# A change to a kernel

A Trainium2 kernel in raw Bass. Each change is traced through the code before it is run; then its result is given, and at the end why.

## The inputs

From the reference program:

~~~python
kernel_name = 'mk_gps_d2_gnn_r8_344d21'
~~~

The reference program's inputs, by name, type and shape:

~~~text
x: float32 [1250, 1024]
src: int32 [21250]
dst: int32 [21250]
L0_gnn_rms_w: float32 [1024]
L0_gnn_W_down: float32 [1024, 256]
L0_gnn_Wl: float32 [256, 256]
L0_gnn_Wr: float32 [256, 256]
L0_gnn_att: float32 [4, 64]
L0_gnn_W_up: float32 [256, 1024]
L0_mix_Wq: float32 [1024, 1024]
L0_mix_bq: float32 [1024]
L0_mix_Wk: float32 [1024, 1024]
L0_mix_bk: float32 [1024]
L0_mix_Wv: float32 [1024, 1024]
L0_mix_bv: float32 [1024]
L0_mix_Wo: float32 [1024, 1024]
L0_mix_bo: float32 [1024]
L0_ffn_gate_w: float32 [1024, 8]
L0_ffn_w1: float32 [8, 1024, 512]
L0_ffn_w2: float32 [8, 512, 1024]
L1_gnn_W_self0: float32 [1024, 1024]
L1_gnn_W_neigh0: float32 [1024, 1024]
L1_gnn_b0: float32 [1024]
L1_gnn_W_self1: float32 [1024, 1024]
L1_gnn_W_neigh1: float32 [1024, 1024]
L1_gnn_b1: float32 [1024]
L1_mix_w_qkv: float32 [1024, 3072]
L1_mix_w_o: float32 [1024, 1024]
L1_ffn_Wg: float32 [1024, 8]
L1_ffn_W1: float32 [8, 1024, 256]
L1_ffn_W2: float32 [8, 256, 1024]
~~~

## The kernel

This version passes the check below. Parts that the changes do not touch are left out, as marked.

~~~python
import math
import concourse.bass as bass
from concourse import mybir
from contextlib import ExitStack
F32 = mybir.dt.float32
F32R = mybir.dt.float32r
BF16 = mybir.dt.bfloat16
F16 = mybir.dt.float16
I32 = mybir.dt.int32
U32 = mybir.dt.uint32
ALU = mybir.AluOpType
ACT = mybir.ActivationFunctionType
AX = mybir.AxisListType
N = 1250
D = 1024
P = 128
R = 125
T = N // R
KD = D // P
CHUNKS = [(0, 418), (418, 416), (834, 416)]
SLAB = 256
# ... lines 22 to 27 stand in the diff
    def __call__(self, ins):
        self.count += 1
        ins.then_inc(self.sem, 1)
        self.eng.wait_ge(self.sem, self.base + self.count)
class Phase:
    def __init__(self, nc, name):
        self.nc, self.name, self.ctx, self.held = nc, name, ExitStack(), []
# ... lines 35 to 41 left out
    def sb(self, name, shape, dt):
        return self.ctx.enter_context(self.nc.sbuf_tensor(f"{self.name}_{name}", shape, dt))
    def ps(self, name, shape, dt=F32):
        return self.ctx.enter_context(self.nc.psum_tensor(f"{self.name}_{name}", shape, dt))
    def sem(self, name):
        self.held.append(self.nc.alloc_semaphore(f"{self.name}_{name}"))
# ... lines 48 to 76 stand in the diff
        dev = ph.sb("dev", [R, 2, 2], F32)
        rstd = ph.sb("rstd", [R, 2, 1], F32)
# ... lines 79 to 81 left out
        s_x = ph.sems("x_in", 2)
        s_var, s_dev, s_y = ph.sem("var"), ph.sem("dev"), ph.sem("y")
        s_tr, s_hi, s_lo = ph.sem("tr"), ph.sem("hi"), ph.sem("lo")
        s_out = ph.sems("out", 2)
# ... lines 86 to 106 stand in the diff
                if dst is not None:
                    for h in range(2):
                        sp.wait_ge(s_out[h], 16 * (T // 2) + 16)
            @block.vector
            def _(dve):
                dve.sem_inc(s_lo, 1)
                with dve.Fori(0, T // 2) as i:
                    link = Link(dve, s_link, 2 * 6 * i)
                    if normalize:
# ... lines 116 to 122 stand in the diff
                            dve.tensor_scalar(dev[:, h, 0:1], mv[:, h, 1:2], 1e-5, None, ALU.add).then_inc(s_var, 1)
                            dve.wait_ge(s_dev, 2 * i + h + 1)
                            link(dve.reciprocal(rstd[:, h, :], dev[:, h, 1:2]))
                            link(dve.tensor_scalar(dev[:, h, 1:2], rstd[:, h, :], rstd[:, h, :], dev[:, h, 0:1],
                                                   ALU.mult, ALU.mult))
                            link(dve.tensor_scalar(dev[:, h, 1:2], dev[:, h, 1:2], -0.5, 1.5, ALU.mult, ALU.add))
                            link(dve.tensor_tensor(rstd[:, h, :], rstd[:, h, :], dev[:, h, 1:2], ALU.mult))
                            dve.wait_ge(s_tr, 2 * i + 1)
                            if dst is not None:
# ... lines 132 to 138 stand in the diff
                        for b in range(2):
                            cols = slice(4 * b, 4 * b + 4)
                            at = bass.ds(2 * R * i + R * h, R)
# ... lines 142 to 144 left out
                        ins.then_inc(s_lo, 1)
                if rms is not None:
                    dve.wait_ge(s_sq, T + 1)
                    dve.tensor_scalar(rms[:, :], sumsq[:, :], 1.0 / D, 1e-6, ALU.mult, ALU.add).then_inc(s_rms, 1)
# ... lines 149 to 152 left out
            def _(act):
                act.sem_inc(s_sq, 1)
                with act.Fori(0, T // 2) as i:
# ... lines 156 to 159 left out
                    for h in range(2):
                        if rms is not None:
                            act.wait_ge(s_y, 2 * i + h + 1)
                            act.wait_ge(s_sq, 2 * i + h + 1)
                            act.activation(square[:, :], y[:, h, :], ACT.Square,
                                           accum_out=sumsq[:, bass.ds(2 * i + h, 1)]).then_inc(s_sq, 1)
                        act.wait_ge(s_tr, 2 * i + h + 2)
                        for b in range(2):
                            ins = act.activation(act_hi[:, 4 * b:4 * b + 4, bass.ds(2 * R * i + R * h, R)],
                                                 pt[h][:, b, 0:4 * R].rearrange("p (k r) -> p k r", k=4), ACT.Copy)
                        ins.then_inc(s_hi, 1)
# ... lines 171 to 180 stand in the diff
                        else:
# ... lines 182 to 190 stand in the diff
EDGES = 21250
# ... lines 192 to 197 left out
PAIRS = ET // 2
KH = HID // P
XW = HD + 2
def mm3(pe, out, lhs, rhs, first, last):
# ... lines 202 to 221 stand in the diff
        units = [(m, c) for m in range(KH) for c in range(len(CHUNKS))]
# ... lines 223 to 236 stand in the diff
                        sp.dma_start(x[t * R:(t + 1) * R, :], out[:, t % 2, j * HID:(j + 1) * HID]) \
                            .then_inc(s_st[t % 2], 16)
                for h in range(2):
                    sp.wait_ge(s_st[h], 32 * T // 2)
            @block.vector
            def _(dve):
                dve.wait_ge(s_w, 32)
                for k in range(KD):
                    dve.tensor_scalar(wd[:, k, :], wd[:, k, :], gain[:, k:k + 1], None, ALU.mult).then_inc(s_gain, 1)
# ... lines 246 to 270 left out
            def _(act):
                act.wait_ge(s_gain, KD)
                act.activation(wd_hi[:, :, :], wd[:, :, :], ACT.Copy).then_inc(s_whi, 1)
                act.wait_ge(s_wlr, 32)
                act.activation(wlr_hi[:, :, :], wlr[:, :, :], ACT.Copy).then_inc(s_whi, 1)
                for u, (m, c) in enumerate(units):
                    o, n = CHUNKS[c]
                    act.wait_ge(s_mm, u + 1)
                    act.activation(d_hi[:, m, o:o + n], bank[u % 4][:, 0:n], ACT.Copy).then_inc(s_hi, 1)
# ... lines 280 to 302 left out
    def __init__(self, ph, src, dst, att, xl, xr, scores, loops, filled):
        self.src, self.dst, self.att, self.xl, self.xr = src, dst, att, xl, xr
        self.scores, self.loops, self.filled = scores, loops, filled
        self.idx = ph.sb("idx", [R, 3, ET], I32)
        self.idf = ph.sb("idf", [R, 2, ET], F32)
        self.now = ph.sb("now", [R, 2 * RING, 3, EB], I32)
        self.gl = ph.sb("gl", [R, RING, EB, HID], F32)
        self.gr = ph.sb("gr", [R, RING, EB, HID], F32)
        self.attb = ph.sb("attb", [R, HID], F32)
        self.e = ph.sb("e", [R, RING, EB, HEADS], F32)
        self.s_idx, self.s_att = ph.sem("idx"), ph.sem("att")
        self.s_now, self.s_e, self.s_sc = ph.sem("now"), ph.sem("e"), ph.sem("sc")
        self.s_g, self.s_link, self.s_turn = ph.sems("g", RING), ph.sem("link"), ph.sem("turn")
# ... lines 316 to 326 left out
        link = Link(dve, self.s_link)
# ... lines 328 to 375 left out
    def __init__(self, edges, dve, g):
        self.edges, self.dve, self.g = edges, dve, g
        self.u = 0 if g is not None else MIX_BATCHES
# ... lines 379 to 384 left out
        link = Link(dve, e.s_link, 3 * b + 3)
# ... lines 386 to 400 left out
        rows = ph.sb("rows", [PAIRS, 2, 2 * R], F32)
# ... lines 402 to 409 left out
        pair = ph.sb("pair", [T, PAIRS], F32)
        out_of = ph.sb("out_of", [T, 2, PAIRS], F32)
        before = ph.sb("before", [T, T], F32)
# ... lines 413 to 425 left out
        s_rows, s_f, s_tr, s_ends = ph.sem("rows"), ph.sem("f"), ph.sem("tr"), ph.sem("ends")
        s_iota, s_link, s_lim, s_pl = ph.sem("iota"), ph.sem("link"), ph.sem("lim"), ph.sem("pl")
# ... lines 428 to 430 left out
        s_at, s_sb, s_st = ph.sem("at"), ph.sem("sb"), ph.sem("st")
# ... lines 432 to 437 left out
            def _(sp):
                for j, a in enumerate((src, dst)):
                    sp.dma_start(rows_i[:, j, :], a.rearrange("(q e) -> q e", e=2 * R)).then_inc(s_rows, 16)
                for t in range(T):
                    sp.wait_ge(s_sb, t + 1)
                    sp.dma_start(at.rearrange("b p d -> p b d")[:, :, t * R:(t + 1) * R], a_tr[:, :, :]) \
                        .then_inc(s_st, 16)
                sp.wait_ge(s_st, 16 * T)
            @block.gpsimd
            def _(pool):
                pool.iota(tile_i[:, :], [[0, 1]], base=0, channel_multiplier=R).then_inc(s_iota, 1)
                pool.iota(pair_i[:, :], [[1, PAIRS]], base=0, channel_multiplier=0).then_inc(s_iota, 1)
                pool.iota(node_i[:, :], [[1, N]], base=0, channel_multiplier=0).then_inc(s_iota, 1)
                pool.memset(before[:, :], 1.0).then_inc(s_const, 1)
                pool.memset(ones[:, :], 1.0).then_inc(s_const, 1)
                pool.memset(nil[:, :], 0.0).then_inc(s_nil, 1)
                pool.wait_ge(s_const, 2)
                pool.affine_select(out=before[:, :], in_=before[:, :], compare_op=ALU.is_gt, fill=0.0,
                                   base=0, pattern=[[1, T]], channel_multiplier=-1).then_inc(s_const, 1)
# ... lines 457 to 522 left out
            def _(act):
                for t in range(T):
                    act.wait_ge(s_a, t + 1)
                    if t:
                        act.wait_ge(s_sb, t)
                    for c, (o, n) in enumerate(CHUNKS):
                        ins = act.activation(a_sb[:, o:o + n], pa[:, c, 0:n], ACT.Copy)
                    ins.then_inc(s_cp, 1)
# ... lines 531 to 573 left out
def gat_phase(nc, scores, at, xl, ident, w_up, bias, part, dst):
    with Phase(nc, "gat") as ph:
# ... lines 576 to 587 left out
        rows_sb = ph.sb("rows", [R, 2, D], F32)
# ... lines 589 to 591 left out
        s_x, s_one = ph.sem("x"), ph.sem("one")
        s_sc, s_cnt, s_loop, s_top = ph.sems("sc", 2), ph.sems("cnt", 2), ph.sem("loop"), ph.sem("top")
        s_p, s_pt, s_w, s_o = ph.sem("p"), ph.sem("pt"), ph.sem("w"), ph.sem("o")
        s_res, s_rt, s_hi, s_lo, s_link = ph.sem("res"), ph.sem("rt"), ph.sem("hi"), ph.sem("lo"), ph.sem("link")
        s_raw, s_uhi, s_ulo, s_bias = ph.sem("raw"), ph.sem("uhi"), ph.sem("ulo"), ph.sem("bias")
        s_rows, s_biased, s_up, s_add, s_st = ph.sems("rows", 2), ph.sem("biased"), ph.sem("up"), ph.sem("add"), ph.sems("st", 2)
# ... lines 598 to 602 left out
        with nc.Block() as block:
# ... lines 604 to 631 left out
            def _(pool):
                pool.memset(vals[:, :, :, HD:XW], 1.0).then_inc(s_one, 1)
                pool.wait_ge(s_bias, 16)
                for t in range(T):
                    pool.wait_ge(s_rows[t % 2], 16 * (t // 2 + 1))
                    pool.tensor_tensor(rows_sb[:, t % 2, :], rows_sb[:, t % 2, :], bb[:, :], ALU.add).then_inc(s_biased, 1)
# ... lines 638 to 698 left out
            def _(pe):
# ... lines 700 to 711 left out
                with pe.Fori(0, T // 2) as i:
                    for h in range(2):
# ... lines 714 to 728 left out
                        pe.wait_ge(s_lo, t + 2)
# ... lines 730 to 734 left out
PAIR = 2 * HD
SLABS = D // PAIR
MHEADS = D // HD
# ... lines 738 to 750 stand in the diff
        raw = ph.sb("raw", [P, 3 * D], F32)
        w_kv = [ph.sb(f"wkv_{s}", [P, KD, 2 * PAIR], F32R) for s in ("hi", "lo")]
        w_q = [ph.sb(f"wq_{s}", [P, KD, PAIR], F32R) for s in ("hi", "lo")]
        kv = [ph.sb(f"kv_{s}", [R, T, W3], F32R) for s in ("hi", "lo")]
# ... lines 755 to 763 left out
        if has_y:
            bias_q = ph.sb("bias_q", [P, SLABS], F32)
            bias_now = ph.sb("bias_now", [P, 2], F32)
            bias_kv = ph.sb("bias_kv", [R, 2 * PAIR], F32)
        bank = [ph.ps(f"bank{b}", [P, BANK]) for b in range(4)]
        pkv = ph.ps("pkv", [P, BANK])
        den = ph.ps("den", [MHEADS, NC, BANK])
        s_raw, s_bias, s_bq = ph.sems("raw", 3), ph.sem("bias"), ph.sem("bq")
        s_kv, s_q, s_n, s_w, s_pair = (ph.sem(x) for x in ("kv", "q", "n", "w", "pair"))
        s_exp, s_hi, s_whi, s_num, s_shi = (ph.sem(x) for x in ("exp", "hi", "whi", "num", "shi"))
        s_y, s_val, s_lo, s_wlo, s_sum, s_slo = (ph.sem(x) for x in ("y", "val", "lo", "wlo", "sum", "slo"))
        s_neg = ph.sem("neg")
# ... lines 776 to 782 stand in the diff
        def num_at(g, n):
            return NC * g + NC + n
# ... lines 785 to 807 left out
        with nc.Block() as block:
            @block.sync
            def _(sp):
                def load(g):
                    cols = slice(g * PAIR, (g + 1) * PAIR)
                    for j, m in enumerate((wk, wv, wq)):
                        if flip:
                            if g:
                                sp.wait_ge(s_w, w_at(g - 1, 2 * j + 2))
                            sp.dma_start(raw[:, j * D:(j + 1) * D], m[cols, :]).then_inc(s_raw[j], 16)
                            continue
                        if g and j != 1:
                            sp.wait_ge(s_wlo, w_at(g - 1, 4 if j == 0 else 6))
                        to = raw[:, 2 * D:].rearrange("p (k n) -> p k n", n=PAIR) if j == 2 else \
                            raw[:, 0:2 * D].rearrange("p (k n) -> p k n", n=2 * PAIR)[:, :, j * PAIR:(j + 1) * PAIR]
                        sp.dma_start(to, m[:, cols].rearrange("(k p) n -> p k n", p=P)).then_inc(s_raw[j], 16)
# ... lines 824 to 834 left out
                if has_y:
                    sp.dma_start(bias_q[:, :], biases[0].rearrange("(k p) -> p k", p=P),
                                 allow_slow_non_contiguous=True).then_inc(s_bq, 16)
# ... lines 838 to 850 left out
            def _(pool):
                pool.memset(nil[:, :], 0.0).then_inc(s_nil, 1)
                pool.memset(one[:, :], 1.0).then_inc(s_one, 1)
                pool.memset(sums_f[:, :], 0.0).then_inc(s_zero, 1)
                if edges is not None:
                    edges.gpsimd(pool, 0, MIX_BATCHES)
            @block.vector
            def _(dve):
# ... lines 859 to 866 stand in the diff
                        u, (p, n) = unit(kind, j), width(kind, j)
                        n = PAIR if kind == "kv" else n
                        dve.wait_ge(s_exp, NU * g + u + 1)
# ... lines 870 to 872 left out
                        else:
                            dve.wait_ge(s_lo, lo_at(g, max(u - 2, 0)))
# ... lines 875 to 881 left out
                    elif kind == "pair":
# ... lines 883 to 885 left out
                        for a in range(2):
                            rows = slice(HD * a, HD * a + HD)
                            dve.tensor_copy(sums_f[rows, rows], pkv[rows, rows])
                        dve.wait_ge(s_col, g + 1)
                        for a in range(2):
                            rows = slice(HD * a, HD * a + HD)
# ... lines 892 to 894 left out
                def finish(g, kind, j):
                    if kind in ("kv", "q"):
# ... lines 897 to 905 left out
                        else:
                            dve.tensor_tensor(kv[1][:, j, 0:PAIR], y[0:R, u % 3, 0:PAIR],
                                              kv[0][:, j, 0:PAIR].bitcast(F32), ALU.subtract)
                            dve.tensor_tensor(kv[1][:, j, PAIR:n], bank[at[kind, j][0]][0:R, PAIR:n],
                                              kv[0][:, j, PAIR:n].bitcast(F32), ALU.subtract).then_inc(s_lo, 1)
# ... lines 911 to 914 left out
                def weights(count, c, b):
                    dve.wait_ge(s_whi, count)
                    hi, lo = w_part(c)
# ... lines 918 to 931 stand in the diff
                            middle(g, *seq[i - 1])
# ... lines 933 to 936 left out
                dve.sem_inc(s_val, NU)
                dve.sem_inc(s_lo, NU)
                dve.sem_inc(s_slo, 1)
# ... lines 940 to 947 left out
                at = {}
# ... lines 949 to 951 left out
                at = banks(steps)
                with dve.Fori(0, SLABS - 1) as g:
                    slab(g, steps)
                at = banks(last_steps)
# ... lines 956 to 967 left out
            def _(act):
# ... lines 969 to 1023 left out
                def slab(g, seq):
                    for i in range(len(seq) + 1):
                        late = i < len(seq) and seq[i][0] == "n"
                        if i < len(seq) and not late:
                            start(g, *seq[i])
                        if i >= 1:
                            finish(g, *seq[i - 1])
                        if late:
                            start(g, *seq[i])
# ... lines 1033 to 1035 left out
                at = {}
                for c in range(WCHUNKS):
                    weights(c + 1, c, c % 4)
                at = banks(steps)
                with act.Fori(0, SLABS - 1) as g:
                    slab(g, steps)
                at = banks(last_steps)
                slab(SLABS - 1, last_steps)
                act.wait_ge(s_z, 2)
                act.activation(z[0][:, :], z_f[:, :], ACT.Copy).then_inc(s_zhi, 1)
            @block.tensor
            def _(pe):
                def free(g, before):
                    if before is None:
                        return
                    kind, j = before
# ... lines 1052 to 1060 stand in the diff
                        pe.wait_ge(s_num, num_at(g, j + 1))
                def transpose(c, b):
# ... lines 1063 to 1066 left out
                    ins.then_inc(s_w, 1)
                def slab(g, seq, at):
                    pe.wait_ge(s_wlo, w_at(g, WCHUNKS))
                    pe.wait_ge(s_num, num_at(g, 0))
                    for kind, j in seq:
# ... lines 1072 to 1075 left out
                        if kind == "kv":
                            rows = slice(j * R, (j + 1) * R)
# ... lines 1078 to 1087 left out
                        elif kind == "w" and flip:
                            if j % 2 == 0:
# ... lines 1090 to 1096 stand in the diff
                            ins.then_inc(s_pair, 1)
                        elif kind == "n":
                            o, n = CHUNKS[j]
                            if j == 0:
                                pe.wait_ge(s_slo, g + 2)
                                pe.wait_ge(s_lo, lo_at(g, NU))
# ... lines 1103 to 1118 left out
                slab(SLABS - 1, last_steps, banks(last_steps))
                for j, (o, n) in enumerate(CHUNKS):
                    ins = pe.matmul(den[:, j, 0:n], nil[:, 0:MHEADS], nil[:, 0:n], start=False, stop=True)
# ... lines 1122 to 1129 stand in the diff
        w = [[ph.sb(f"w{h}_{s}", [P, KD, SLAB], F32R) for s in ("hi", "lo")] for h in range(2)]
# ... lines 1131 to 1137 stand in the diff
        def chunk(c, h):
            if flip:
                i, half = c // 2, c % 2
# ... lines 1141 to 1144 left out
        with nc.Block() as block:
            @block.sync
            def _(sp):
                def slab(g):
                    cols = slice(g * SLAB, (g + 1) * SLAB)
# ... lines 1150 to 1154 left out
                    if flip:
                        sp.dma_start(raw[:, :].rearrange("p (i k) -> p i k", i=2),
                                     wo[cols, :].rearrange("(i p) k -> p i k", p=P)).then_inc(s_raw, 16)
                    else:
                        sp.dma_start(raw[:, :].rearrange("p (k n) -> p k n", n=SLAB),
                                     wo[:, cols].rearrange("(k p) n -> p k n", p=P)).then_inc(s_raw, 16)
                def rows(g):
                    cols = slice(g * SLAB, (g + 1) * SLAB)
                    if g >= 2:
                        sp.wait_ge(s_st[g % 2], 16 * (g // 2))
# ... lines 1165 to 1180 stand in the diff
                        .then_inc(s_st[g % 2], 16)
                for h in range(2):
                    sp.wait_ge(s_st[h], 16 * NSLAB // 2)
            @block.gpsimd
            def _(pool):
                pool.memset(head_f[:, :], 1.0).then_inc(s_one, 1)
                pool.wait_ge(s_one, 1)
                pool.affine_select(out=head_f[:, :], in_=head_f[:, :], compare_op=ALU.is_ge, fill=0.0,
                                   base=0, pattern=[[1, D]], channel_multiplier=-HD).then_inc(s_one, 1)
                pool.wait_ge(s_one, 2)
                pool.affine_select(out=head_f[:, :], in_=head_f[:, :], compare_op=ALU.is_ge, fill=0.0,
                                   base=HD - 1, pattern=[[-1, D]], channel_multiplier=HD).then_inc(s_one, 1)
                if edges is not None:
                    edges.gpsimd(pool, MIX_BATCHES, BATCHES)
            @block.vector
            def _(dve):
# ... lines 1197 to 1201 left out
                dve.tensor_copy(head[:, :], head_f[:, :]).then_inc(s_head, 1)
                for c in range(WC):
# ... lines 1204 to 1218 stand in the diff
                    for t in range(T):
                        u = T * g + t
                        if g + 1 < NSLAB and t in (2, 4, 6, 8):
# ... lines 1222 to 1232 left out
            def _(act):
                def split(g, c):
                    if flip:
                        act.wait_ge(s_w, WC * g + c + 1)
# ... lines 1237 to 1241 left out
                    act.activation(hi, whole, ACT.Copy).then_inc(s_whi, 1)
                for c in range(WC):
# ... lines 1244 to 1250 stand in the diff
            @block.tensor
            def _(pe):
                def transpose(g, c):
                    pe.wait_ge(s_raw, 16 * (g + 1))
                    n = WC * g + c
                    if c >= NC:
                        pe.wait_ge(s_wlo, n - NC + 1)
                    elif g:
                        pe.wait_ge(s_wlo, WC * g)
                    i, half = c // 2, c % 2
                    for k in range(4):
                        at = i * D + (4 * half + k) * P
# ... lines 1263 to 1293 left out
LIST = 3
PARTS = 5
CAPR = CAP0 // LIST
# ... lines 1297 to 1323 left out
    wide_ps = ph.ps("wide", [E_N, NC, BANK])
# ... lines 1325 to 1350 left out
        link = Link(dve, s_l)
        wide = top[:, :].unsqueeze(2).to_broadcast([R, T, E_N])
# ... lines 1353 to 1380 left out
        ins = pe.matmul(out[:, :, :], under[:, :], mask[:, :, :], start=True, stop=False)
# ... lines 1382 to 1402 left out
    s_l, s_picked = ph.sem("s_link"), ph.sem("picked")
# ... lines 1404 to 1433 left out
        link = Link(dve, s_l, 4 * BITS)
# ... lines 1435 to 1448 left out
        ins = pe.transpose(pt[:, t // 4, (t % 4) * R:(t % 4 + 1) * R], x[:, t, :], ident[0:R, 0:R])
# ... lines 1450 to 1453 left out
        ins = dve.tensor_copy(out[:, 4 * b * R:4 * b * R + n], pt[:, b, 0:n])
# ... lines 1455 to 1457 left out
        prob, s_prob, _, g_sync, g_scalar, g_tensor, g_vector = gate_steps(ph, nc, ident)
        picked, before, p_pool, p_tensor, p_vector = pick_steps(ph, nc, prob, s_prob, CAP0)
# ... lines 1460 to 1474 left out
        s_hot, s_used, s_got, s_link = ph.sem("hot"), ph.sem("used"), ph.sem("got"), ph.sem("link")
        with nc.Block() as block:
            @block.sync
            def _(sp):
                g_sync(sp, gate_w)
            @block.gpsimd
            def _(pool):
                p_pool(pool)
                pool.memset(nil[:, :], 0.0).then_inc(s_nil, 1)
                pool.iota(tile_i[:, :], [[1, T]], base=0, channel_multiplier=0).then_inc(s_iota, 1)
                pool.iota(row_i[:, :], [[0, T]], base=0, channel_multiplier=1).then_inc(s_iota, 1)
                pool.iota(slot_i[:, :], [[1, CAP0]], base=0, channel_multiplier=0).then_inc(s_iota, 1)
            @block.scalar
            def _(act):
                g_scalar(act)
# ... lines 1490 to 1543 left out
        rows = ph.sb("rows", [CAPR, 2, LIST, D], F32)
# ... lines 1545 to 1555 left out
        s_tr, s_xhi, s_xlo = ph.sem("tr"), ph.sem("xhi"), ph.sem("xlo")
# ... lines 1557 to 1562 left out
            def _(sp):
                for e in range(E_N):
                    if e:
                        sp.wait_ge(s_alo, e)
                    sp.dma_start(raw[:, 0, :].rearrange("p (k h) -> p k h", h=H0),
                                 w1[e].rearrange("(k p) h -> p k h", p=P)).then_inc(s_raw[0], 16)
                    if e:
                        sp.wait_ge(s_blo, e)
                    sp.dma_start(raw[:, 1, :].rearrange("p (k d) -> p k d", d=D),
                                 w2[e].rearrange("(k p) d -> p k d", p=P)).then_inc(s_raw[1], 16)
# ... lines 1573 to 1699 left out
        add = ph.sb("add", [R, 2, SLAB], F32)
# ... lines 1701 to 1708 left out
        s_add, s_sum, s_own, s_agg = ph.sems("add", 2), ph.sem("sum"), ph.sem("own"), ph.sem("agg")
        s_part, s_tot, s_out, s_st = ph.sem("part"), ph.sem("tot"), ph.sem("out"), ph.sems("st", 2)
# ... lines 1711 to 1718 left out
                def slab(s):
                    if s:
                        sp.wait_ge(s_wlo, s)
                    m = (w_neigh, w_self)[s % 2]
                    sp.dma_start(raw[:, :, :], m[:, s // 2 * SLAB:(s // 2 + 1) * SLAB].rearrange("(k p) n -> p k n", p=P)) \
                        .then_inc(s_raw, 16)
# ... lines 1725 to 1746 left out
            def _(pool):
                if resid is not None:
                    pool.wait_ge(s_bias, 16)
                    for u in range(tiles):
                        g = u // T
                        pool.wait_ge(s_add[u % 2], 16 * (u // 2 + 1))
                        pool.tensor_tensor(add[:, u % 2, :], add[:, u % 2, :], bb[:, g * SLAB:(g + 1) * SLAB], ALU.add) \
                            .then_inc(s_sum, 1)
# ... lines 1755 to 1847 left out
        picked, _, p_pool, p_tensor, p_vector = pick_steps(ph, nc, prob, s_prob, CAP1)
# ... lines 1849 to 1859 left out
        before = ph.sb("before", [E_N, E_N], F32)
# ... lines 1861 to 1869 left out
        s_tr, s_link, s_hot = (ph.sem(x) for x in ("tr", "link", "hot"))
        s_iota, s_const, s_size, s_start = (ph.sem(x) for x in ("iota", "const", "size", "start"))
        s_val, s_slot, s_ends, s_ex, s_row = (ph.sem(x) for x in ("val", "slot", "ends", "ex", "row"))
        s_free, s_fill, s_put, s_done = (ph.sem(x) for x in ("free", "fill", "put", "done"))
        with nc.Block() as block:
            @block.sync
            def _(sp):
                g_sync(sp, gate_w)
                sp.wait_ge(s_free, 2)
                sp.dma_start(slots.rearrange("(b p) c -> p b c", p=P), free[:, :, :]).then_inc(s_fill, 16)
# ... lines 1880 to 1899 left out
            def _(act):
                g_scalar(act)
# ... lines 1902 to 1959 left out
    DEEP = 3
    with Phase(nc, "block") as ph:
        now = ph.sb("now", [P, BLOCKS, 2], F32)
        rows = ph.sb("rows", [P, DEEP, D], F32)
# ... lines 1964 to 1978 left out
        s_zero, s_whi, s_wlo = ph.sem("zero"), ph.sem("whi"), ph.sem("wlo")
        s_tr, s_thi, s_tlo = ph.sem("tr"), ph.sem("thi"), ph.sem("tlo")
# ... lines 1981 to 1986 left out
            def _(sp):
                sp.dma_start(now[:, :, :], slots.rearrange("(b p) c -> p b c", p=P)).then_inc(s_now, 16)
                for n in range(BLOCKS):
                    h = n % 2
                    e = sp.value_load(expert_of[0:1, n:n + 1], min_val=0, max_val=E_N - 1)
                    if n >= 2:
                        sp.wait_ge(s_wlo, 2 * (n - 2) + 1)
                    sp.dma_start(raw[:, h, 0, :].rearrange("p (k h) -> p k h", h=H1),
                                 w1[bass.ds(e, 1)].rearrange("e (k p) h -> p (e k) h", p=P)).then_inc(s_raw[0][h], 16)
                    if n >= 2:
                        sp.wait_ge(s_wlo, 2 * (n - 2) + 2)
                    sp.dma_start(raw[:, h, 1, :].rearrange("p (k d) -> p k d", d=D),
                                 w2[bass.ds(e, 1)].rearrange("e (k p) d -> p (e k) d", p=P)).then_inc(s_raw[1][h], 16)
# ... lines 2000 to 2128 left out
def gps_kernel(nc, x, src, dst, rms_w, w_down, wl, wr, att, w_up, wq, bq, wk, bk, wv, bv, wo, bo,
# ... lines 2130 to 2132 left out
        return nc.dram_tensor(name, shape, F32, kind="Internal").ap()
    scores, at = dram("scores", (N * N, HEADS)), dram("at", (T, R, N))
    xl, xr = dram("xl", (N, HID)), dram("xr", (N, HID))
    mixt = [dram(f"mixt{i}", (D, N)) for i in range(2)]
    xs = [dram(f"x{i}", (N, D)) for i in range(2)]
    y = [dram(f"y{i}", (N, D)) for i in range(2)]
    hidden, resid, part = (dram(x, (N, D)) for x in ("hidden", "resid", "part"))
    slots = dram("slots", (BLOCKS * P, 2))
    with Phase(nc, "all") as keep:
        ident = keep.sb("ident", [P, P], F32)
# ... lines 2143 to 2146 left out
        with Phase(nc, "ffn0") as ffn0:
            chosen = ffn0.sb("chosen", [CAPR, LIST, E_N], I32)
            share = ffn0.sb("share", [CAPR, LIST, E_N], F32)
# ... lines 2150 to 2163 stand in the diff
                        output_phase(nc, "out0", *act, mixt[0], z, wo, True, ident, x, part, edges)
            count_phase(nc, src, dst, ident, at, deg_inv)
            gat_phase(nc, scores, at, xl, ident, w_up, bo, part, xs[0])
# ... lines 2167 to 2209 left out
~~~

## The check

Each version is built for the chip and then run in the instruction-level simulator with its race detector on. The run must end, and the outputs must be finite and agree with the reference within bounds. A version can fail by a data race, a semaphore race, a deadlock, NaN or inf, wrong values, a read of memory that it has not written, or a refusal by the build. The simulator fills memory that was never written with NaN and refuses most reads of bytes that still belong to an earlier tile.

## Change 1, to the kernel above

~~~diff
--- before.py
+++ after.py
@@ -22,6 +22,7 @@
 NSLAB = D // SLAB
 BANK = 512
 NEG = -1.0e30
+HOLE = N // 5
 class Link:
     def __init__(self, eng, sem, base=0):
         self.eng, self.sem, self.base, self.count = eng, sem, base, 0
@@ -48,29 +49,20 @@
         return self.held[-1]
     def sems(self, name, n):
         return [self.sem(f"{name}{i}") for i in range(n)]
-def constants_phase(nc, ident, hole, scores):
+def constants_phase(nc, ident, hole):
     with Phase(nc, "const") as ph:
-        s_zero, s_id, s_hole = ph.sem("zero"), ph.sem("id"), ph.sem("hole")
-        s_fill = nc.alloc_semaphore("scores_filled")
-        rows = scores.rearrange("(t p s) h -> t p (s h)", p=R, s=N)
+        s_zero, s_id = ph.sem("zero"), ph.sem("id")
         with nc.Block() as block:
             @block.gpsimd
             def _(pool):
                 pool.memset(ident[:, :], 0.0).then_inc(s_zero, 1)
-                pool.memset(hole[:, :], NEG).then_inc(s_hole, 1)
+                pool.memset(hole[:, :], NEG)
                 pool.wait_ge(s_zero, 1)
                 pool.affine_select(out=ident[:, :], in_=ident[:, :], compare_op=ALU.not_equal, fill=1.0,
                                    base=0, pattern=[[-1, P]], channel_multiplier=1).then_inc(s_id, 1)
-            @block.sync
-            def _(sp):
-                sp.wait_ge(s_hole, 1)
-                for t in range(T):
-                    for h in range(4):
-                        sp.dma_start(rows[t][:, h * N:(h + 1) * N], hole[:, :]).then_inc(s_fill, 16)
-        return s_fill, 16 * 4 * T
-def norm_phase(nc, name, src, act_hi, act_lo, ident, dst=None, rms=None, normalize=True):
+def norm_phase(nc, name, src, act_hi, act_lo, ident, dst=None, rms=None, normalize=True, load=None, fill=None):
     with Phase(nc, name) as ph:
-        x = ph.sb("x", [R, 2, D], F32)
+        x = ph.sb("x", [R, T, D], F32)
         y = ph.sb("y", [R, 2, D], F32)
         stats = ph.sb("stats", [R, 2, 2, 6], F32)
         mv = ph.sb("mv", [R, 2, 2], F32)
@@ -86,21 +78,19 @@
         s_link, s_sq, s_rms, s_rdev = ph.sem("link"), ph.sem("sq"), ph.sem("rms"), ph.sem("rdev")
         rows = src.rearrange("(t p) c -> t p c", p=R)
         out_rows = dst.rearrange("(t p) c -> t p c", p=R) if dst is not None else None
-        feed = y if normalize else x
         with nc.Block() as block:
             @block.sync
             def _(sp):
-                def load(t):
-                    if t >= 2:
-                        sp.wait_ge(s_y if normalize else s_tr, t - 1 if normalize else t)
-                    sp.dma_start(x[:, t % 2, :], rows[t]).then_inc(s_x[t % 2], 16)
                 if dst is not None:
                     for h in range(2):
                         sp.sem_inc(s_out[h], 16)
-                load(0)
                 for t in range(T):
-                    if t + 1 < T:
-                        load(t + 1)
+                    if t >= 2:
+                        sp.wait_ge(s_x[t % 2], 16 * (t // 2))
+                    sp.dma_start(x[:, t, :], rows[t]).then_inc(s_x[t % 2], 16)
+                if load is not None:
+                    load(sp)
+                for t in range(T):
                     if dst is not None:
                         sp.wait_ge(s_y, t + 1)
                         sp.dma_start(out_rows[t], y[:, t % 2, :]).then_inc(s_out[t % 2], 16)
@@ -116,7 +106,7 @@
                         for h in range(2):
                             dve.wait_ge(s_x[h], 16 * i + 16)
                             for half in range(2):
-                                ins = dve.bn_stats(stats[:, h, half, :], x[:, h, half * BANK:(half + 1) * BANK])
+                                ins = dve.bn_stats(stats[:, h, half, :], x[:, bass.ds(2 * i + h, 1), half * BANK:(half + 1) * BANK].rearrange("p t c -> p (t c)"))
                             link(ins)
                             dve.memset(dev[:, h, 0:1], 0.0)
                             link(dve.bn_aggr(mv[:, h, :], stats[:, h, :, :].rearrange("p a b -> p (a b)")))
@@ -132,7 +122,7 @@
                                 dve.wait_ge(s_out[h], 16 * i + 16)
                             if rms is not None:
                                 dve.wait_ge(s_sq, 2 * i + 1)
-                            dve.tensor_scalar(y[:, h, :], x[:, h, :], mv[:, h, 0:1], rstd[:, h, :],
+                            dve.tensor_scalar(y[:, h, :], x[:, bass.ds(2 * i + h, 1), :].rearrange("p t c -> p (t c)"), mv[:, h, 0:1], rstd[:, h, :],
                                               ALU.subtract, ALU.mult).then_inc(s_y, 1)
                     for h in range(2):
                         dve.wait_ge(s_hi, 2 * i + h + 1)
@@ -171,10 +161,20 @@
                 if rms is not None:
                     act.wait_ge(s_rms, 1)
                     act.activation(sumsq[:, :], rms[:, :], ACT.Sqrt).then_inc(s_rdev, 1)
+            @block.gpsimd
+            def _(pool):
+                if fill is not None:
+                    scores, hole, s_fill = fill
+                    to = scores.rearrange("(t p s) h -> t p (s h)", p=R, s=N)
+                    for h in range(2):
+                        pool.wait_ge(s_x[h], 16 * T // 2)
+                    for t in range(T):
+                        for a in range(HEADS):
+                            pool.dma_start(to[t][:, a * N:(a + 1) * N].rearrange("p (i c) -> p i c", c=HOLE),
+                                           hole[:, :].unsqueeze(1).to_broadcast([R, N // HOLE, HOLE])).then_inc(s_fill, 16)
             @block.tensor
             def _(pe):
-                pe.sem_inc(s_tr, 1)
-                with pe.Fori(0, T // 2) as i:
+                def pair(i):
                     for h in range(2):
                         if normalize:
                             pe.wait_ge(s_y, 2 * i + h + 1)
@@ -182,9 +182,17 @@
                             pe.wait_ge(s_x[h], 16 * i + 16)
                         pe.wait_ge(s_lo, 2 * i + 1)
                         for k in range(KD):
+                            cols = slice(k * P, (k + 1) * P)
                             ins = pe.transpose(pt[h][:, k // 4, (k % 4) * R:(k % 4 + 1) * R],
-                                               feed[:, h, k * P:(k + 1) * P], ident[0:R, 0:R])
+                                               y[:, h, cols] if normalize else x[:, 2 * i + h, cols], ident[0:R, 0:R])
                         ins.then_inc(s_tr, 1)
+                pe.sem_inc(s_tr, 1)
+                if normalize:
+                    with pe.Fori(0, T // 2) as i:
+                        pair(i)
+                else:
+                    for i in range(T // 2):
+                        pair(i)
 HID = 256
 HEADS = 4
 HD = HID // HEADS
@@ -202,20 +210,34 @@
     pe.matmul(out, lhs[0], rhs[0], start=first, stop=False)
     pe.matmul(out, lhs[0], rhs[1], start=False, stop=False)
     return pe.matmul(out, lhs[1], rhs[0], start=False, stop=last)
-def gat_project_phase(nc, act_hi, act_lo, rms, rms_w, w_down, wl, wr, att, xl, xr, loops):
+class GatWeights:
+    def __init__(self, ph, rms_w, w_down, wl, wr, att):
+        self.sources = rms_w, w_down, wl, wr, att
+        self.wd = ph.sb("wd", [P, KD, HID], F32)
+        self.gain = ph.sb("gain", [P, KD], F32)
+        self.wlr = ph.sb("wlr", [P, KH, 2 * HID], F32)
+        self.attb = ph.sb("attb", [R, HID], F32)
+        self.s_w, self.s_wlr, self.s_att = ph.sem("w"), ph.sem("wlr"), ph.sem("att")
+    def load(self, sp):
+        rms_w, w_down, wl, wr, att = self.sources
+        sp.dma_start(self.wd[:, :, :], w_down.rearrange("(k p) n -> p k n", p=P)).then_inc(self.s_w, 16)
+        sp.dma_start(self.gain[:, :], rms_w.rearrange("(k p) -> p k", p=P),
+                     allow_slow_non_contiguous=True).then_inc(self.s_w, 16)
+        for j, w in enumerate((wl, wr)):
+            sp.dma_start(self.wlr[:, :, j * HID:(j + 1) * HID], w.rearrange("(k p) n -> p k n", p=P)).then_inc(self.s_wlr, 16)
+        sp.dma_start(self.attb[:, :], att.rearrange("(o h) d -> o (h d)", o=1).to_broadcast([R, HID])).then_inc(self.s_att, 16)
+def gat_project_phase(nc, act_hi, act_lo, rms, weights, xl, xr, loops):
     with Phase(nc, "proj") as ph:
-        wd = ph.sb("wd", [P, KD, HID], F32)
+        wd, gain, wlr, attb = weights.wd, weights.gain, weights.wlr, weights.attb
+        s_w, s_wlr, s_att = weights.s_w, weights.s_wlr, weights.s_att
         wd_hi, wd_lo = (ph.sb(f"wd_{s}", [P, KD, HID], F32R) for s in ("hi", "lo"))
-        gain = ph.sb("gain", [P, KD], F32)
-        wlr = ph.sb("wlr", [P, KH, 2 * HID], F32)
         wlr_hi, wlr_lo = (ph.sb(f"wlr_{s}", [P, KH, 2 * HID], F32R) for s in ("hi", "lo"))
         d_hi, d_lo = (ph.sb(f"down_{s}", [P, KH, N], F32R) for s in ("hi", "lo"))
         out = ph.sb("out", [R, 2, 2 * HID], F32)
-        attb = ph.sb("attb", [R, HID], F32)
         self_ = ph.sb("self", [R, HID], F32)
-        s_att, s_link = ph.sem("att"), ph.sem("link")
+        s_link = ph.sem("link")
         bank = [ph.ps(f"bank{b}", [P, BANK]) for b in range(4)]
-        s_w, s_wlr, s_gain = ph.sem("w"), ph.sem("wlr"), ph.sem("scaled")
+        s_gain = ph.sem("scaled")
         s_whi, s_wlo = ph.sem("whi"), ph.sem("wlo")
         s_mm, s_hi, s_lo = ph.sem("mm"), ph.sem("hi"), ph.sem("lo")
         s_xm, s_xo, s_st = ph.sem("xm"), ph.sem("xo"), ph.sems("st", 2)
@@ -223,14 +245,6 @@
         with nc.Block() as block:
             @block.sync
             def _(sp):
-                sp.dma_start(wd[:, :, :], w_down.rearrange("(k p) n -> p k n", p=P)).then_inc(s_w, 16)
-                sp.dma_start(gain[:, :], rms_w.rearrange("(k p) -> p k", p=P),
-                             allow_slow_non_contiguous=True).then_inc(s_w, 16)
-                for j, w in enumerate((wl, wr)):
-                    sp.dma_start(wlr[:, :, j * HID:(j + 1) * HID], w.rearrange("(k p) n -> p k n", p=P)) \
-                        .then_inc(s_wlr, 16)
-                sp.dma_start(attb[:, :], att.rearrange("(o h) d -> o (h d)", o=1).to_broadcast([R, HID])) \
-                    .then_inc(s_att, 16)
                 for t in range(T):
                     sp.wait_ge(s_xo, t + 1)
                     for j, x in enumerate((xl, xr)):
@@ -738,13 +752,14 @@
 NC = len(CHUNKS)
 QW = CHUNKS[0][1]
 WCHUNKS = 6
-EDGE_STEPS = {10 + 3 + 6 + 1 + 3: (1, 3, 5, 7, 9, 11, 14, 18), 10 + 3 + 1 + 3: (1, 3, 5, 7, 9, 10, 11, 13)}
+EDGE_STEPS = {23: (1, 3, 5, 7, 9, 11, 15, 20), 17: (1, 3, 5, 7, 9, 11, 13, 16)}
 def mix_phase(nc, name, act_hi, act_lo, wq, wk, wv, biases, sum_eps, flip, ident, mixt, z, edges=None):
-    steps = [("kv", t) for t in range(T)] + \
-            [("q", 0), ("w", 0), ("w", 1), ("q", 1), ("w", 2), ("w", 3), ("pair", 0), ("q", 2), ("w", 4), ("w", 5)] + \
+    steps = [("q", 0), ("q", 1)] + [("kv", t) for t in range(T)] + \
+            [("w", 0), ("w", 1), ("q", 2), ("w", 2), ("w", 3), ("pair", 0), ("w", 4), ("w", 5)] + \
             [("n", j) for j in range(NC)]
     last_steps = [s for s in steps if s[0] != "w"]
-    NU = T + NC
+    units = [s for s in steps if s[0] in ("q", "kv")]
+    NU = len(units)
     has_y = biases is not None
     W3 = 3 * PAIR
     with Phase(nc, name) as ph:
@@ -776,7 +791,7 @@
         s_st, s_nil, s_one, s_zero = ph.sems("st", NC), ph.sem("nil"), ph.sem("one"), ph.sem("zero")
         s_den, s_z, s_zhi, s_col, s_bnow = (ph.sem(x) for x in ("den", "z", "zhi", "col", "bnow"))
         def unit(kind, j):
-            return j if kind == "kv" else T + j
+            return units.index((kind, j))
         def val_at(g, n):
             return NU * g + NU + n
         lo_at = val_at
@@ -859,8 +874,9 @@
                 def start(g, kind, j):
                     if kind == "kv" and has_y:
                         dve.wait_ge(s_kv, T * g + j + 1)
-                        dve.wait_ge(s_lo, lo_at(g, max(j - 2, 0)))
-                        dve.tensor_tensor(y[0:R, j % 3, 0:2 * PAIR], bank[at[kind, j][0]][0:R, 0:2 * PAIR],
+                        u = unit(kind, j)
+                        dve.wait_ge(s_lo, lo_at(g, max(u - 2, 0)))
+                        dve.tensor_tensor(y[0:R, u % 3, 0:2 * PAIR], bank[at[kind, j][0]][0:R, 0:2 * PAIR],
                                           bias_kv[:, :], ALU.add).then_inc(s_y, 1)
                 def middle(g, kind, j):
                     if kind in ("kv", "q"):
@@ -918,14 +934,13 @@
                     dve.tensor_tensor(lo, w_raw(c, b), hi.bitcast(F32), ALU.subtract).then_inc(s_wlo, 1)
                 def slab(g, seq):
                     if has_y:
+                        dve.wait_ge(s_val, val_at(g, 0))
+                        dve.tensor_scalar(bias_now[:, 0:1], bias_q[:, bass.ds(g, 1)], -1.0, None, ALU.mult)
+                        dve.tensor_scalar(bias_now[:, 1:2], bias_q[:, bass.ds(g, 1)], 1.0, None, ALU.add) \
+                           .then_inc(s_bnow, 1)
                         dve.wait_ge(s_bias, 32 * g + 32)
                     todo = edges.turns(dve, g) if edges is not None else None
                     for i in range(len(seq) + 2):
-                        if has_y and i == T // 2:
-                            dve.wait_ge(s_val, val_at(g, 1))
-                            dve.tensor_scalar(bias_now[:, 0:1], bias_q[:, bass.ds(g, 1)], -1.0, None, ALU.mult)
-                            dve.tensor_scalar(bias_now[:, 1:2], bias_q[:, bass.ds(g, 1)], 1.0, None, ALU.add) \
-                               .then_inc(s_bnow, 1)
                         if i < len(seq):
                             start(g, *seq[i])
                         if 1 <= i <= len(seq):
@@ -1052,9 +1067,9 @@
                     if kind == "kv" and has_y:
                         pe.wait_ge(s_y, T * g + j + 1)
                     elif kind == "kv":
-                        pe.wait_ge(s_lo, lo_at(g, j + 1))
+                        pe.wait_ge(s_lo, lo_at(g, unit(kind, j) + 1))
                     elif kind == "q":
-                        pe.wait_ge(s_val, val_at(g, T + j + 1))
+                        pe.wait_ge(s_val, val_at(g, unit(kind, j) + 1))
                     elif kind == "w":
                         pe.wait_ge(s_wlo, w_at(g + 1, j + 1))
                     else:
@@ -1090,7 +1105,7 @@
                                 pe.wait_ge(s_raw[j // 2], 16 * g + 32)
                             transpose(j, b)
                         elif kind == "pair":
-                            pe.wait_ge(s_lo, lo_at(g, T))
+                            pe.wait_ge(s_lo, lo_at(g, unit("kv", T - 1) + 1))
                             for t in range(T):
                                 ins = mm3(pe, pkv[:, 0:2 * PAIR], [x[:, t, 0:PAIR] for x in kv],
                                           [x[:, t, PAIR:] for x in kv], t == 0, t == T - 1)
@@ -1122,8 +1137,9 @@
                 ins.then_inc(s_den, 1)
 def output_phase(nc, name, act_hi, act_lo, mixt, z, wo, flip, ident, resid, dst, edges=None):
     WC = 4
+    DEEP = 4
     with Phase(nc, name) as ph:
-        part = ph.sb("part", [P, 2, N], F32)
+        part = ph.sb("part", [P, DEEP, N], F32)
         head_f = ph.sb("head_f", [MHEADS, D], F32)
         head = ph.sb("head", [MHEADS, D], F32R)
         raw = ph.sb("raw", [P, 2 * D], F32)
@@ -1131,7 +1147,7 @@
         res = ph.sb("res", [R, 2, T, SLAB], F32)
         bank = [ph.ps(f"bank{b}", [P, BANK]) for b in range(4)]
         wide = [ph.ps(f"wide{b}", [P, BANK]) for b in range(NC)]
-        s_part, s_scaled, s_phi, s_plo = ph.sems("part", 2), ph.sem("scaled"), ph.sem("phi"), ph.sem("plo")
+        s_part, s_scaled, s_phi, s_plo = ph.sems("part", DEEP), ph.sem("scaled"), ph.sem("phi"), ph.sem("plo")
         s_one, s_head, s_zb = ph.sem("one"), ph.sem("head"), ph.sem("zb")
         s_raw, s_w, s_whi, s_wlo = ph.sem("raw"), ph.sem("w"), ph.sem("whi"), ph.sem("wlo")
         s_res, s_mm, s_out, s_st = ph.sems("res", 2), ph.sem("mm"), ph.sem("out"), ph.sems("st", 2)
@@ -1165,16 +1181,18 @@
                     sp.dma_start(res[:, g % 2, :, :], resid[:, cols].rearrange("(t p) n -> p t n", p=R)) \
                         .then_inc(s_res[g % 2], 16)
                 for k in range(KD):
-                    if k >= 2:
-                        sp.wait_ge(s_plo, k - 1)
-                    sp.dma_start(part[:, k % 2, :], mixt[k * P:(k + 1) * P, :]).then_inc(s_part[k % 2], 16)
+                    if k >= DEEP:
+                        sp.wait_ge(s_plo, k - DEEP + 1)
+                    sp.dma_start(part[:, k % DEEP, :], mixt[k * P:(k + 1) * P, :]).then_inc(s_part[k % DEEP], 16)
                     if k == 0:
                         slab(0)
                 rows(0)
+                slab(1)
                 for g in range(NSLAB):
                     if g + 1 < NSLAB:
-                        slab(g + 1)
                         rows(g + 1)
+                    if g + 2 < NSLAB:
+                        slab(g + 2)
                     sp.wait_ge(s_out, T * (g + 1))
                     cols = slice(g * SLAB, (g + 1) * SLAB)
                     sp.dma_start(dst[:, cols].rearrange("(t p) n -> p t n", p=R), res[:, g % 2, :, :]) \
@@ -1204,15 +1222,15 @@
                     split(0, c)
                 for k in range(KD + 1):
                     if k < KD:
-                        dve.wait_ge(s_part[k % 2], 16 * (k // 2 + 1))
+                        dve.wait_ge(s_part[k % DEEP], 16 * (k // DEEP + 1))
                         dve.wait_ge(s_zb, k + 1)
                         for j, (o, n) in enumerate(CHUNKS):
-                            ins = dve.tensor_tensor(part[:, k % 2, o:o + n], part[:, k % 2, o:o + n], wide[j][:, 0:n],
+                            ins = dve.tensor_tensor(part[:, k % DEEP, o:o + n], part[:, k % DEEP, o:o + n], wide[j][:, 0:n],
                                                     ALU.mult)
                         ins.then_inc(s_scaled, 1)
                     if k:
                         dve.wait_ge(s_phi, k)
-                        dve.tensor_tensor(act_lo[:, k - 1, :], part[:, (k - 1) % 2, :], act_hi[:, k - 1, :].bitcast(F32),
+                        dve.tensor_tensor(act_lo[:, k - 1, :], part[:, (k - 1) % DEEP, :], act_hi[:, k - 1, :].bitcast(F32),
                                           ALU.subtract).then_inc(s_plo, 1)
                 todo = edges.turns(dve, None) if edges is not None else None
                 for g in range(NSLAB):
@@ -1244,7 +1262,7 @@
                     split(0, c)
                 for k in range(KD):
                     act.wait_ge(s_scaled, k + 1)
-                    act.activation(act_hi[:, k, :], part[:, k % 2, :], ACT.Copy).then_inc(s_phi, 1)
+                    act.activation(act_hi[:, k, :], part[:, k % DEEP, :], ACT.Copy).then_inc(s_phi, 1)
                 for g in range(1, NSLAB):
                     for c in range(WC):
                         split(g, c)
@@ -2150,14 +2168,16 @@
             with Phase(nc, "layer0") as layer:
                 act = activations(layer)
                 loops = layer.sb("loops", [R, T, HEADS], F32)
+                hole = layer.sb("hole", [R, HOLE], F32)
+                s_fill = layer.sem("filled")
                 with Phase(nc, "front") as front:
-                    hole = front.sb("hole", [R, N], F32)
                     rms = front.sb("rms", [R, T], F32)
-                    filled = constants_phase(nc, ident, hole, scores)
-                    norm_phase(nc, "norm0", x, *act, ident, rms=rms)
-                    gat_project_phase(nc, *act, rms, rms_w, w_down, wl, wr, att, xl, xr, loops)
+                    weights = GatWeights(front, rms_w, w_down, wl, wr, att)
+                    constants_phase(nc, ident, hole)
+                    norm_phase(nc, "norm0", x, *act, ident, rms=rms, load=weights.load, fill=(scores, hole, s_fill))
+                    gat_project_phase(nc, *act, rms, weights, xl, xr, loops)
                 with Phase(nc, "edge") as edge:
-                    edges = Edges(edge, src, dst, att, xl, xr, scores, loops, filled)
+                    edges = Edges(edge, src, dst, att, xl, xr, scores, loops, (s_fill, 16 * HEADS * T))
                     with Phase(nc, "sums0") as sums:
                         z = [sums.sb(f"z_{s}", [MHEADS, N], F32R) for s in ("hi", "lo")]
                         mix_phase(nc, "mix0", *act, wq, wk, wv, [bq, bk, bv], 1e-6, True, ident, mixt[0], z, edges)
~~~

### Trace

1. The hunks in order.
 - `HOLE = N // 5` = 250.
 - `constants_phase` loses its SP block, `s_hole` and `s_fill`. The hole memset loses its increment.
 - `norm_phase`: `x` becomes `[R, T, D]`. Loads throttle on `s_x`. Weight loads and a Pool fill are added. `bn_stats` and the final `tensor_scalar` read `x` through `bass.ds`. The PE body becomes `pair(i)`, unrolled when not normalizing.
 - `GatWeights` takes `wd, gain, wlr, attb` and three semaphores out of `proj`.
 - `mix_phase`: q0 and q1 go first, `unit` is renumbered, `bias_now` moves to the slab's head, and `EDGE_STEPS` changes.
 - `output_phase`: `part` gets four slots, and `slab(g + 2)` is issued ahead.
 - Top level: `hole` and `s_fill` move to `layer`.

2. Is `hole` ordered before the fill reads it? `pool.memset(hole[:, :], NEG)` has no increment, and the reader is a DMA in the next phase's Block. `ident` leaves the same Block with `s_id`, which no printed line awaits, and PE reads it in the next phase. Both rest on the end of the Block, whose lines are not printed. Inside the Block nothing reads `hole`, and the fill is issued only after `s_x` waits in the later Block. On the printed lines this holds to the degree that `ident` does.

3. Fill shapes. `to[t]` is [125, 5000], since N*HEADS = 5000. A slice `a*N:(a+1)*N` is 1250 wide and becomes [125, 5, 250]. The source `hole.unsqueeze(1)` is broadcast to [125, 5, 250]. A source may repeat in a DMA, by the Trainium skill's DMA page, and no destination element is named twice. The DMAs number 10*4 = 40, so 640 increments, and the constant passed is 16*4*10 = 640. Forty DMAs share one semaphore, but a wait for the full 640 is met only when all have landed. The consumer's wait is in left-out lines of `Edges`, fed the same kind of pair as before. `hole` and `s_fill` live in `layer`, which encloses `edge`, so neither is released early.

4. The `x` loads. For t = 2, SP waits `s_x[0]` at 16; for t = 9, it waits `s_x[1]` at 64. Each semaphore therefore has one DMA in flight, and a partial count cannot stand for an earlier transfer. DVE at i = 0, h = 0 waits 16 and reads tile 0; i = 2, h = 1 waits 48 and reads tile 5; i = 4, h = 1 waits 80 and reads tile 9. Pool waits 16*10//2 = 80 on both, which is the final value. No slot of `x` is reused, so the removed `s_y`/`s_tr` load waits guard nothing.

5. Is the `x[:, bass.ds(2 * i + h, 1), ...]` operand legal? The middle dim has size 1, so `p (t c)` is a plain row of 512 or 1024 elements; its step of 1024 is never taken. The form with a dynamic offset already occurs in `act_hi[..., bass.ds(...)]`. In the unrolled branch `2 * i + h` is a Python integer, and the `s_lo`, `s_y` and `s_tr` counts are unchanged. `y[:, h, cols]` is what `feed` was when normalizing.

6. `GatWeights`. Its tiles are allocated in `front` before `norm0` and outlive it. `load(sp)` writes `wd` and `gain` with 32 on `s_w`, `wlr` with 32 on `s_wlr`, and `attb` with 16 on `s_att`. DVE waits `s_w` at 32 and ACT waits `s_wlr` at 32, so the DMAs may still be flying when the norm Block ends. The semaphores belong to `front`, not to `norm0`.

7. Mix counts. `steps`: 2 + 10 + 2 + 1 + 2 + 1 + 2 + 3 = 23; without w, 17. Both keys of `EDGE_STEPS` match, each tuple has 8 entries as before, and the maxima 20 and 16 lie inside the loop of 25 or 19. `units` = q0, q1, kv0..kv9, q2, so NU = 13 as before, and the numbering is the processing order, so counted semaphores still count units in turn.

8. The `y` ring. Unit u uses slot u % 3, whose last user is u-3, so u-2 completions are needed. kv0 is u = 2 and waits `lo_at(g, 0)`: all of the previous slab. kv5 is u = 7 and waits for 5, so units 0..4 are done, and slot 1 was unit 4. At iteration i DVE has issued `finish` through step i-3, so it does not wait on its own future. q2 is u = 12 at step 14; unit 9 (kv7) is step 9, long finished.

9. Can q0 of slab g+1 overwrite data that the n steps of slab g still read? PE starts each slab with `pe.wait_ge(s_num, num_at(g, 0))`, which is all earlier n results evacuated. New q values can exist only after PE's q0 matmul, which follows that wait. The same head waits `w_at(g, WCHUNKS)`, so `w_q` is complete before q0 uses it. w4 and w5, which renew `w_q`, still follow q2; w0 still follows kv9.

10. `bias_now`. DVE waits `val_at(g, 0)` = 13g + 13, every unit of the previous slab, then rewrites. ACT's reads precede `s_exp`, which precedes `s_val`, so they are closed. All of those increments were caused before this point, so no cycle arises. At g = 0 the initial `sem_inc(s_val, NU)` meets it. Does `bias_q` have a wait on `s_bq` early enough? No printed line of `slab` held it before, so it lies in left-out lines, and nothing printed shows it late.

11. `pair` waits for 12 units, kv9 included. `free` uses `unit`+1 for q and for plain kv. `s_y` remains T*g+j+1, since only kv increments it in `start`. The bank table is left out but derives from `steps`.

12. Output. `part` slot k % 4: k = 4 waits `s_plo` 1, which is k = 0 done; k = 7 waits 4. DVE waits 16*(k//4+1): 16 for k = 0..3, 32 for 4..7. ACT's read precedes `s_phi`, which precedes `s_plo`.

13. Does prefetching `slab(2)` before the store of g = 0 block SP? The slab's own wait is in left-out lines. Weights of slab 1 are split at t = 2, 4, 6, 8 of slab 0, which needs only `raw` 1 and `res` 0, both already issued. `rows(2)` waits `s_st[0]` 16, and store 0 was issued in the earlier trip. `slab(3)` likewise needs splits made during slab 1, with `rows(1)` already issued. No cycle appears.

14. Space. `x` grows 32 KiB in a phase that holds 80000 bytes of activations and modest tiles, well below the limit. `output_phase` grows 10000 bytes: its own tiles make 89632, activations 80000, z 10000; the edge rings' size is left out, so no total can be formed.

15. The forecast is a pass. The riskiest new access is the early q0 write into a buffer that the previous slab's n steps read, closed by `pe.wait_ge(s_num, num_at(g, 0))`. Residual risk lies in the SBUF total of the output phase and the unseen waits on `s_bq` and in `slab`.

Verdict before the run: it passes the check (chance of passing: 77 in 100).

### Result

The version passed the check.

## Why change 1 passed

A near version failed with a semaphore race:

~~~text
SemaphoreRace: DVE (I-23151) waits for semaphore $104 norm0_x_in0 >= 16, which can be met by SP (I-86) (incremented it to 16) and also by SP (I-94) (incremented it to 80): on hardware the wait may pass after either.
~~~

From that version to this one:

~~~diff
--- before.py
+++ after.py
@@ -86,4 +86,6 @@
                         sp.sem_inc(s_out[h], 16)
                 for t in range(T):
+                    if t >= 2:
+                        sp.wait_ge(s_x[t % 2], 16 * (t // 2))
                     sp.dma_start(x[:, t, :], rows[t]).then_inc(s_x[t % 2], 16)
                 if load is not None:
~~~

Giving `x` the shape `[R, T, D]` removes slot reuse, so no load needs to wait for a reader. The place that could break is the semaphore: five loads each share `s_x[0]` and `s_x[1]`, while DVE waits for intermediate counts, `16 * i + 16`.

The Trainium skill's DMA page states the rule: a DMA's engines add their increments independently, so with two DMAs in flight on one semaphore a count of 16 may mix parts of both.

`sp.wait_ge(s_x[t % 2], 16 * (t // 2))` closes it. Load t = 2 waits for 16 and t = 8 for 64, so one DMA per semaphore is outstanding and 16 can mean only tile 0.

The near version lacks exactly that wait and its `if t >= 2:`. Its message names `norm0_x_in0 >= 16`, met by SP I-86 reaching 16 and by I-94 reaching 80, which is the fifth load, 16 * 5. DVE could then read tile 0 before all of it had landed.

The kernel before the change was protected by the load's wait on `s_y` or `s_tr`. Sharing in the fill's `s_fill` and in `s_w` is different: Pool issues 40 fill DMAs for the full 640 and the two loads on `s_w` are awaited at their full 32.

The trace in hindsight. Step 4 decided it: it ran the new SP wait by hand and found one DMA in flight per semaphore, which is what the near version loses. Its last sentence gives too little: the removed `s_y`/`s_tr` waits guarded more than slot reuse, because they also kept the loads on one semaphore apart, and only the new SP wait makes them needless. The recounted values agree: 640 for the fill, 13 units and 23 or 17 steps in the mix, 89632 bytes of own tiles in the output phase.

Step 2 rested on the unprinted end of the Block, step 10 on unseen waits for `s_bq`, step 13 on the unseen wait in `slab`, and step 14 on an unformed total. The pass settles these for the build and simulator; a chip run is not run.

To carry over. When a load ring becomes one slot per tile, check whether the removed slot wait also kept loads sharing a semaphore apart. A wait for an intermediate count of DMA increments needs each increment that it does not count to be ordered after the wait or after the increments that it counts.
